# A change to a kernel

A Trainium2 kernel in raw Bass for eight cores. Each change is traced through the code before it is run; then its result is given, and at the end why.

## The inputs

From the reference program:

~~~python
kernel_name = 'mk_adj_resnorm_d2_adj_r2_579776'
_drawn_inputs = setup_inputs
def setup_inputs(seed: int=0):
    np.random.seed(seed)
    _w = jnp.asarray
    def _rec_inputs():
        import jax
        import jax.numpy as jnp
        _gk = jax.random.key(seed)
        x = 7.22e-05 + 1 * jax.random.normal(jax.random.fold_in(_gk, 1), (8, 1024, 256), jnp.float32)
        _w = (1.0 + jnp.arange(1024, dtype=jnp.float32)) ** (-0.5)
        _w = _w / _w.mean()
        _pij = jnp.clip(0.0078125 * _w[:, None] * _w[None, :], 0.0, 1.0)
        _a = jax.random.uniform(jax.random.fold_in(_gk, 2), (8, 1024, 1024)) < _pij
        _a = jnp.logical_or(_a, jnp.swapaxes(_a, -1, -2))
        _a = jnp.logical_or(_a, jnp.eye(1024, dtype=bool))
        _af = _a.astype(jnp.float32)
        _af = _af * jax.random.uniform(jax.random.fold_in(_gk, 3), (8, 1024, 1024), jnp.float32, 0.05, 1)
        adj = _af
        return (x, adj)
    x, adj = _rec_inputs()
    def _L0_gnn_setup():
        import jax, jax.numpy as jnp
        import numpy as np
        key = jax.random.key(seed)
        k1, k2, k3 = jax.random.split(key, 3)
        B, N, F, D = (8, 1024, 256, 256)
        x = jax.random.normal(k1, (B, N, F), dtype=jnp.float32)
        a = jax.random.uniform(k2, (B, N, N), dtype=jnp.float32)
        kernel = jax.random.normal(k3, (F, D), dtype=jnp.float32) * (1.0 / np.sqrt(F))
        return {'x': x, 'a': a, 'kernel': kernel}
    _L0_gnn_all = _L0_gnn_setup()
    _L0_gnn_in = {k: v for k, v in _L0_gnn_all.items() if k in ('kernel',)}
    del _L0_gnn_all
    def _L1_gnn_setup():
        import jax, jax.numpy as jnp
        import numpy as np
        EPS = 1e-06
        key = jax.random.key(seed)
        k1, k2, k3 = jax.random.split(key, 3)
        B, N, F, O = (8, 2048, 256, 256)
        x = jax.random.normal(k1, (B, N, F), dtype=jnp.float32)
        adj = jax.random.uniform(k2, (B, N, N), dtype=jnp.float32)
        W = jax.random.normal(k3, (O, 2 * F), dtype=jnp.float32) * (1.0 / np.sqrt(2 * F))
        return {'x': x, 'adj': adj, 'W': W}
    _L1_gnn_all = _L1_gnn_setup()
    _L1_gnn_in = {k: v for k, v in _L1_gnn_all.items() if k in ('W',)}
    del _L1_gnn_all
    return {'x': x, 'adj': adj, 'L0_gnn_kernel': _L0_gnn_in['kernel'], 'L1_gnn_W': _L1_gnn_in['W']}
def setup_inputs(seed=0):
    import zlib
    import numpy as np
    out = dict(_drawn_inputs(seed))
    spreads = {}
    factors = {}
    for name, (base, spread) in spreads.items():
        noise = np.random.default_rng([zlib.crc32(name.encode()), seed]).standard_normal(out[name].shape)
        drawn = base * np.exp(spread * noise) if base else spread * noise
        out[name] = jnp.asarray(drawn.astype(out[name].dtype))
    for name, factor in factors.items():
        out[name] = (out[name] * factor).astype(out[name].dtype)
    return out
~~~

## The kernel

This version passes the check below. Parts that the changes do not touch are left out, as marked.

~~~python
import concourse.bass as bass
from concourse import mybir
from contextlib import ExitStack
P = 128
def graph_layers(nc: bass.Bass, adjt: bass.AP, x: bass.AP, xt: bass.AP, k0: bass.AP, w1: bass.AP, out: bass.AP):
    fp32, fp16, bf16, u32 = mybir.dt.float32, mybir.dt.float16, mybir.dt.bfloat16, mybir.dt.uint32
    ALU = mybir.AluOpType
    ACT = mybir.ActivationFunctionType
    AX = mybir.AxisListType
    T = adjt.shape[0]
    F = x.shape[2]
    FT = F // P
    PIECES = xt.shape[0]
    PER = T // PIECES
# ... lines 15 to 24 stand in the diff
    WARM_UPS = 16
    assert T == 8 and PER == 2 and FT == 2
    OF_ADJ, OF_W, COLUMNS = [0, 1, 2, 4, 5, 6, 7, 8], 3, 9
    BATCHES = [(0, 1), (1, 1), (2, 1), (3, 2), (5, 1), (6, 1), (7, 2)]
    WA3, A67 = 3, 6
    BATCH_OF = [0, 1, 2, 3, 4, 5, 6, 6]
    ctx = ExitStack()
    with ctx:
        def sb(name, shape, dt=fp32):
            return ctx.enter_context(nc.sbuf_tensor(name, shape, dt))
        def ps(name):
            return ctx.enter_context(nc.psum_tensor(name, [P, 512], fp32))
        def sem(name):
            return ctx.enter_context(nc.semaphore(name))
        def sems(name, n):
# ... lines 40 to 46 stand in the diff
        x_in, x_up = sb("x_in", [P, T, F]), sb("x_up", [P, T, F])
# ... lines 48 to 67 stand in the diff
        agg_ps = [ps(f"agg_ps{i}") for i in range(3)]
# ... lines 69 to 75 stand in the diff
            return slice(PER * p, PER * (p + 1))
        def y_pair(p):
            return y_banks[p][:].rearrange("p (t f) -> p t f", t=PER)
        def half(h):
            return slice(h * F // 2, (h + 1) * F // 2)
        def last_bank(h):
            return agg1_ps[(T - 1 + h) % LATE]
# ... lines 83 to 97 stand in the diff
        tr_done, x1th_ready, x1tl_ready = sem("tr_done"), sem("x1th_ready"), sem("x1tl_ready")
        uz_done, u_ready, zh_ready, zl_ready = sem("uz_done"), sem("u_ready"), sem("zh_ready"), sem("zl_ready")
# ... lines 100 to 105 stand in the diff
        def _(sp):
            def load_xt(p):
# ... lines 108 to 129 stand in the diff
                sp.wait_ge(out_ready, end)
                sp.dma_start(out[:, first:end], res[:, first:end]).then_inc(stored, 16)
            sp.wait_ge(stored, 16 * len(STORES))
        @block.gpsimd
        def _(pool):
            nc.gpsimd.memset(ident[:], 0.0).then_inc(ident_zero, 1)
            pool.wait_ge(ident_zero, 1)
# ... lines 137 to 177 stand in the diff
            def project_y(p):
                pe.wait_ge(xt_loaded[p], 16)
                for t in range(PER):
                    for k in range(FT):
                        last = nc.tensor.matmul(y_pair(p)[:, t], xt_in[:, p, k, t * P:(t + 1) * P], k_in[:, k],
                                                start=(k == 0), stop=(k == FT - 1))
                last.then_inc(y_done, 1)
            def sum_rows(i):
                pe.wait_ge(abs_ready, i // PER + 1)
                for k in range(FT):
# ... lines 188 to 193 stand in the diff
                    if BATCH_OF[i] == b:
# ... lines 195 to 215 stand in the diff
            def high_y_low(i):
                for k in range(T):
                    if i == 0 and k % PER == 0:
                        pe.wait_ge(yl_ready, k // PER + 1)
                    nc.tensor.matmul(agg_ps[i % 3][:, 0:F], adj_block(adj_h, i, k), y_l[:, k], start=False, stop=False)
            def low_y_high(i):
                pe.wait_ge(adjl_ready, i + 1)
                for k in range(T):
                    last = nc.tensor.matmul(agg_ps[i % 3][:, 0:F + 1], adj_block(adj_l, i, k), y_h[:, k, 0:F + 1],
                                            start=False, stop=(k == T - 1))
                last.then_inc(agg0_done, 1)
            def aggregate1(i, first=0, end=T):
# ... lines 228 to 234 stand in the diff
                    else:
                        pe.wait_ge(v_ready, i - LATE + 1)
                for k in range(first, end):
                    if i < LATE:
                        pe.wait_ge(zl_ready, k + 1)
                    nc.tensor.matmul(bank[:, 0:F], adj_block(adj_h, i, k), z_h[:, k], start=(k == 0), stop=False)
                    nc.tensor.matmul(bank[:, 0:F], adj_block(adj_h, i, k), z_l[:, k], start=False, stop=False)
                    last = nc.tensor.matmul(bank[:, 0:F], adj_block(adj_l, i, k), z_h[:, k], start=False, stop=(k == T - 1))
                if end == T:
                    last.then_inc(agg1_done, 1)
            def aggregate1_last():
                i = T - 1
                for h in range(2):
                    bank = last_bank(h)[:, half(h)]
                    pe.wait_ge(v_ready, i + h - LATE + 1)
                    for k in range(T):
                        nc.tensor.matmul(bank, adj_block(adj_h, i, k), z_h[:, k, half(h)], start=(k == 0), stop=False)
                        nc.tensor.matmul(bank, adj_block(adj_h, i, k), z_l[:, k, half(h)], start=False, stop=False)
                        last = nc.tensor.matmul(bank, adj_block(adj_l, i, k), z_h[:, k, half(h)], start=False, stop=(k == T - 1))
                    last.then_inc(agg1_done, 1)
            def transpose_x1(i):
# ... lines 256 to 261 stand in the diff
            def project_uz(i):
                pe.wait_ge(x1tl_ready, i + 1)
# ... lines 264 to 277 stand in the diff
                nc.tensor.matmul(agg_ps[2][:, 0:2 * P], warm[:, 0:P], warm[:], start=True, stop=True)
            pe.wait_ge(k_loaded, 16)
# ... lines 280 to 300 stand in the diff
            high_y_high(1)
            high_y_low(1)
            low_y_high(1)
            sum_magnitudes(WA3)
            high_y_high(2)
# ... lines 306 to 361 stand in the diff
            def root(layer, i):
                act.wait_ge(moments_ready[layer], i + 1)
                if layer == 0:
                    act.wait_ge(eps0_ready, BATCH_OF[i] + 1)
                nc.scalar.activation(std[:, layer, i:i + 1], moments[:, layer, i, 1:2], ACT.Sqrt, bias=eps1[:] if layer else col(eps0, i),
                                     scale=1.0 if layer else 1.0 / X1_UP ** 2).then_inc(std_ready[layer], 1)
            def x1t_high(i):
# ... lines 369 to 375 stand in the diff
            def take_u(i):
                if i == 0:
                    act.wait_ge(inv_w_ready, 1)
                act.wait_ge(zl_ready, i + 1)
# ... lines 380 to 412 stand in the diff
            for i in range(T):
# ... lines 414 to 442 stand in the diff
                nc.vector.scalar_tensor_tensor(adj_l[:, i], adj_in[:, i], col(scale, OF_ADJ[i]), adj_h[:, i],
                                               ALU.mult, ALU.subtract).then_inc(adjl_ready, 1)
            def w_low():
                dve.wait_ge(wh_ready, 1)
                nc.vector.scalar_tensor_tensor(w_l[:], w_in[:], col(scale, OF_W), w_h[:], ALU.mult, ALU.subtract).then_inc(wl_ready, 1)
            def add_x(i):
                if i == 0:
                    dve.wait_ge(masked_ready, 1)
                dve.wait_ge(agg0_done, i + 1)
                dve.wait_ge(xup_ready, i + 1)
                nc.vector.scalar_tensor_tensor(pre0[:, i], agg_ps[i % 3][:, 0:F], col(masked, i), x_up[:, i], ALU.max, ALU.add).then_inc(pre0_ready, 1)
            def sums(layer, i):
                dve.wait_ge((pre0_ready, pre1_ready)[layer], i + 1)
# ... lines 456 to 460 left out
            def negate_mean(i):
                dve.wait_ge(moments_ready[0], i + 1)
                nc.vector.tensor_scalar(col(less_mean, i), moments[:, 0, i, 0:1], -1.0, None, ALU.mult).then_inc(less_ready, 1)
            def inverse_root(layer, i):
                dve.wait_ge(std_ready[layer], i + 1)
                nc.vector.reciprocal(rstd[:, layer, i:i + 1], std[:, layer, i:i + 1]).then_inc(rstd_ready[layer], 1)
            def norm1(i):
                dve.wait_ge(rstd_ready[1], i + 1)
                nc.vector.tensor_scalar(res[:, i], pre1[:, i % 2], moments[:, 1, i, 0:1], rstd[:, 1, i:i + 1], ALU.subtract, ALU.mult).then_inc(out_ready, 1)
            def keep_degree(i):
                dve.wait_ge(agg0_done, i + 1)
# ... lines 472 to 479 stand in the diff
            def norm0_first(i):
                add_x(i)
                keep_degree(i)
                sums(0, i)
                variance(0, i)
                negate_mean(i)
            def inverse_degrees():
                nc.vector.tensor_scalar(deg_q[:], col(scale, OF_W), Z_DOWN, None, ALU.mult).then_inc(deg_step, 1)
                for first, end in ((0, 3), (3, T)):
                    nc.vector.tensor_scalar(deg_least[:, first:end], scale[:, OF_ADJ[first]:OF_ADJ[end - 1] + 1], DEG_EPS, None, ALU.mult).then_inc(deg_step, 1)
                dve.wait_ge(deg_kept_ready, T)
                dve.wait_ge(deg_step, 3)
                nc.vector.tensor_tensor(deg[:], deg_kept[:], deg_least[:], ALU.max).then_inc(deg_step, 1)
                dve.wait_ge(deg_step, 4)
                nc.vector.tensor_scalar(deg_scaled[:], deg[:], deg_q[:], None, ALU.mult).then_inc(deg_step, 1)
                dve.wait_ge(deg_step, 5)
                nc.vector.reciprocal(rdeg[:], deg_scaled[:]).then_inc(rdeg_ready, 1)
            def divide(i):
# ... lines 498 to 501 left out
                nc.vector.scalar_tensor_tensor(v[:, i % 2], agg1_ps[i % LATE][:, 0:F], rdeg[:, i:i + 1], u[:, i],
                                               ALU.mult, ALU.add).then_inc(v_ready, 1)
            def residual(i):
                dve.wait_ge(v_ready, i + 1)
                nc.vector.scalar_tensor_tensor(pre1[:, i % 2], v[:, i % 2], 0.0, x1[:, i], ALU.max, ALU.add).then_inc(pre1_ready, 1)
            def divide_half(h):
                dve.wait_ge(u_ready, T)
                dve.wait_ge(agg1_done, T + h)
                nc.vector.scalar_tensor_tensor(v[:, (T - 1) % 2, half(h)], last_bank(h)[:, half(h)], rdeg[:, T - 1:T],
                                               u[:, T - 1, half(h)], ALU.mult, ALU.add).then_inc(v_ready, 1)
            def residual_half(h):
                dve.wait_ge(v_ready, T + h)
                nc.vector.scalar_tensor_tensor(pre1[:, (T - 1) % 2, half(h)], v[:, (T - 1) % 2, half(h)], 0.0, x1[:, T - 1, half(h)],
                                               ALU.max, ALU.add).then_inc(pre1_ready, 1)
# ... lines 516 to 617 stand in the diff
            sums(1, 0)
            for i in range(1, T - 2):
                divide(i)
                variance(1, i - 1)
                residual(i)
                inverse_root(1, i - 1)
                sums(1, i)
                norm1(i - 1)
            i, last = T - 2, T - 1
            variance(1, i - 1)
            inverse_root(1, i - 1)
# ... lines 629 to 635 left out
            inverse_root(1, i)
# ... lines 637 to 640 left out
            variance(1, last)
            norm1(i)
            inverse_root(1, last)
            norm1(last)
def kernel(x, adj, L0_gnn_kernel, L1_gnn_W):
    import numpy as np
    import concourse.bacc as bacc
    from concourse.bass_utils import run_bass_kernel_spmd
    x, adj, k0, w1 = (np.asarray(a) for a in (x, adj, L0_gnn_kernel, L1_gnn_W))
    B, N, F = x.shape
    T, FT = N // P, F // P
    PIECES = T // 2
    split = {
        "adjt": adj.reshape(B, T, P, T, P).transpose(0, 1, 4, 3, 2).reshape(B, T, P, T * P),
        "x": x.reshape(B, T, P, F).transpose(0, 2, 1, 3),
        "xt": x.reshape(B, PIECES, N // PIECES, FT, P).transpose(0, 1, 4, 3, 2),
    }
    shared = {
        "k0": k0.reshape(FT, P, F).transpose(1, 0, 2),
        "w1": w1.reshape(F, 2, FT, P).transpose(3, 2, 1, 0).reshape(P, FT, 2 * F),
# ... lines 661 to 665 left out
    out = nc.dram_tensor("out", (P, T, F), mybir.dt.float32, kind="ExternalOutput").ap()
    graph_layers(nc, aps["adjt"], aps["x"], aps["xt"], aps["k0"], aps["w1"], out)
    results = run_bass_kernel_spmd(nc, per_core, core_ids=list(range(B))).results
    return np.stack([r["out"].transpose(1, 0, 2).reshape(N, F) for r in results])
~~~

## The check

Each version is built for the chip and then run in the instruction-level simulator with its race detector on. The run must end, and the outputs must be finite and agree with the reference within bounds. A version can fail by a data race, a semaphore race, a deadlock, NaN or inf, wrong values, a read of memory that it has not written, or a refusal by the build. The simulator fills memory that was never written with NaN and refuses most reads of bytes that still belong to an earlier tile.

## Change 1, to the kernel above

~~~diff
--- before.py
+++ after.py
@@ -15,10 +15,10 @@
     N = T * P
     LN_EPS = 1e-5
     DEG_EPS = 1e-6
-    TOP = 2.0 ** 14
+    DOWN = 2.0 ** -13
     LEAST = 2.0 ** -20
+    LEAST_Y = 2.0 ** -10
     EXPONENT = 0x7F800000
-    Y_TOP = 2.0 ** 5
     X1_UP = 2.0 ** 11
     Z_DOWN = 2.0 ** -19
     MASKED = 2.0 ** 40
@@ -40,7 +40,8 @@
             return [sem(f"{name}{i}") for i in range(n)]
         warm = sb("warm", [P, 2 * P], fp16)
         ident = sb("ident", [P, P])
-        ones = sb("ones", [P, P], bf16)
+        ones = sb("ones", [P, 1], bf16)
+        down, least, least_y = sb("down", [P, P], bf16), sb("least", [P, 2], bf16), sb("least_y", [P, 1], bf16)
         ones_row = sb("ones_row", [1, P])
         k_in, w_in = sb("k_in", [P, FT, F]), sb("w_in", [P, FT, 2 * F])
         xt_in, xt_abs = sb("xt_in", [P, PIECES, FT, PER * P]), sb("xt_abs", [P, PIECES, FT, PER * P], bf16)
@@ -48,20 +49,20 @@
         adj_in = sb("adj_in", [P, T, N])
         adj_h, adj_l = sb("adj_h", [P, T, N], fp16), sb("adj_l", [P, T, N], fp16)
         w_h, w_l = sb("w_h", [P, FT, 2 * F], fp16), sb("w_l", [P, FT, 2 * F], fp16)
+        y = sb("y", [P, T, F])
         y_h, y_l = sb("y_h", [P, T, F + 2], fp16), sb("y_l", [P, T, F], fp16)
         z_h, z_l = sb("z_h", [P, T, F], fp16), sb("z_l", [P, T, F], fp16)
         pre0, x1 = sb("pre0", [P, T, F]), sb("x1", [P, T, F])
-        x1t_h, x1t_l = sb("x1t_h", [P, 2, FT, P], fp16), sb("x1t_l", [P, 2, FT, P], fp16)
+        x1t_h, x1t_l = sb("x1t_h", [P, T, FT, P], fp16), sb("x1t_l", [P, T, FT, P], fp16)
         u, v, pre1, res = sb("u", [P, T, F]), sb("v", [P, 2, F]), sb("pre1", [P, 2, F]), sb("res", [P, T, F])
         stats, moments = sb("stats", [P, 2, T, 6]), sb("moments", [P, 2, T, 2])
         last_stats = sb("last_stats", [P, 2, 6])
         std, rstd, less_mean = sb("std", [P, 2, T]), sb("rstd", [P, 2, T]), sb("less_mean", [P, T])
         eps1, root_first = sb("eps1", [P, 1]), sb("root_first", [P, 1])
-        k_mag, x_mags, x_mag = sb("k_mag", [P, 1]), sb("x_mags", [P, PIECES]), sb("x_mag", [P, 1])
-        k_top, k_row, x_top = sb("k_top", [1, 1]), sb("k_row", [1, P]), sb("x_top", [1, 1])
-        y_raw, y_s, masked = sb("y_raw", [P, 1]), sb("y_s", [P, 1]), sb("masked", [P, T])
+        k_mag, k_top, k_row, k_down = sb("k_mag", [P, 1]), sb("k_top", [1, 1]), sb("k_row", [1, P]), sb("k_down", [P, P], bf16)
+        x_sums, y_s, masked = sb("x_sums", [P, PIECES], bf16), sb("y_s", [P, 1]), sb("masked", [P, T])
         mag = sb("mag", [P, COLUMNS], bf16)
-        raw_inv, scale, inv_w = sb("raw_inv", [P, COLUMNS]), sb("scale", [P, COLUMNS]), sb("inv_w", [P, 1])
+        scale, inv_w = sb("scale", [P, COLUMNS]), sb("inv_w", [P, 1])
         up, eps0 = sb("up", [P, T]), sb("eps0", [P, T])
         deg, deg_least, deg_q = sb("deg", [P, T]), sb("deg_least", [P, T]), sb("deg_q", [P, 1])
         deg_kept, deg_scaled, rdeg = sb("deg_kept", [P, T]), sb("deg_scaled", [P, T]), sb("rdeg", [P, T])
@@ -69,7 +70,7 @@
         sum_ps = ps("sum_ps")
         tr_ps, uz_ps = [ps(f"tr_ps{i}") for i in range(2)], [ps(f"uz_ps{i}") for i in range(2)]
         y_banks = uz_ps + tr_ps
-        k_top_ps, x_top_ps, y_top_ps, mask_ps = agg_ps[0], agg_ps[1], sum_ps, agg_ps[2]
+        k_ps, y_sum_ps, mask_ps = agg_ps[0], agg_ps[1], agg_ps[2]
         agg1_ps = [sum_ps, agg_ps[2], agg_ps[0], agg_ps[1]]
         LATE = len(agg1_ps)
         def pair(p):
@@ -83,15 +84,15 @@
         def col(tile, c):
             return tile[:, c:c + 1]
         k_loaded, w_loaded, stored = sem("k_loaded"), sem("w_loaded"), sem("stored")
-        xt_loaded, adj_loaded, x_loaded = sems("xt_loaded", PIECES), sems("adj_loaded", T), sems("x_loaded", 2)
+        xt_loaded, adj_loaded, x_loaded = sems("xt_loaded", PIECES), sems("adj_loaded", T), sems("x_loaded", 3)
         warm_ready, ident_zero, ident_ready, consts = sem("warm_ready"), sem("ident_zero"), sem("ident_ready"), sem("consts")
         k_mag_ready, k_top_done, k_top_ready, k_row_ready = sem("k_mag_ready"), sem("k_top_done"), sem("k_top_ready"), sem("k_row_ready")
-        x_mags_ready, x_mag_ready, x_top_done, x_top_ready = sem("x_mags_ready"), sem("x_mag_ready"), sem("x_top_done"), sem("x_top_ready")
-        y_top_done, y_raw_ready, ys_ready = sem("y_top_done"), sem("y_raw_ready"), sem("ys_ready")
+        k_all_done, k_down_ready, y_sum_done, ys_ready = sem("k_all_done"), sem("k_down_ready"), sem("y_sum_done"), sem("ys_ready")
+        yf_ready = sems("yf_ready", PIECES)
         abs_ready, mask_done, masked_ready = sem("abs_ready"), sem("mask_done"), sem("masked_ready")
         mag_ready, w_mag_ready = sems("mag_ready", T), sem("w_mag_ready")
-        sum_done, raw_ready, scale_ready, up_ready = (sems(n, len(BATCHES)) for n in ("sum_done", "raw_ready", "scale_ready", "up_ready"))
-        eps0_ready, xup_ready, inv_w_ready = sem("eps0_ready"), sem("xup_ready"), sem("inv_w_ready")
+        sum_done, scale_ready = sems("sum_done", len(BATCHES)), sems("scale_ready", len(BATCHES))
+        up_ready, eps0_ready, xup_ready, inv_w_ready = sem("up_ready"), sem("eps0_ready"), sem("xup_ready"), sem("inv_w_ready")
         y_done, yh_ready, yl_ready = sem("y_done"), sem("yh_ready"), sem("yl_ready")
         adjh_ready, adjl_ready, wh_ready, wl_ready = sem("adjh_ready"), sem("adjl_ready"), sem("wh_ready"), sem("wl_ready")
         agg0_done, pre0_ready, less_ready, x1_ready = sem("agg0_done"), sem("pre0_ready"), sem("less_ready"), sem("x1_ready")
@@ -100,6 +101,8 @@
         deg_kept_ready, deg_step, rdeg_ready = sem("deg_kept_ready"), sem("deg_step"), sem("rdeg_ready")
         agg1_done, v_ready, pre1_ready, out_ready = sem("agg1_done"), sem("v_ready"), sem("pre1_ready"), sem("out_ready")
         stats_ready, moments_ready, std_ready, rstd_ready = (sems(n, 2) for n in ("stats_ready", "moments_ready", "std_ready", "rstd_ready"))
+        X_PARTS = [(0, 2), (2, 4), (4, T)]
+        X_PART_OF = [0, 0, 1, 1, 2, 2, 2, 2]
         STORES = [(0, T // 2), (T // 2, T - 2), (T - 2, T - 1), (T - 1, T)]
         block = ctx.enter_context(nc.Block())
         @block.sync
@@ -108,22 +111,22 @@
                 sp.dma_start(xt_in[:, p], xt[p]).then_inc(xt_loaded[p], 16)
             def load_adj(i):
                 sp.dma_start(adj_in[:, i], adjt[i]).then_inc(adj_loaded[i], 16)
-            def load_x(h):
-                at = slice(h * T // 2, (h + 1) * T // 2)
-                sp.dma_start(x_in[:, at], x[:, at]).then_inc(x_loaded[h], 16)
+            def load_x(part):
+                first, end = X_PARTS[part]
+                sp.dma_start(x_in[:, first:end], x[:, first:end]).then_inc(x_loaded[part], 16)
             sp.dma_start(k_in[:], k0).then_inc(k_loaded, 16)
-            for p in range(PIECES - 1):
+            for p in range(PIECES):
                 load_xt(p)
             load_adj(0)
-            load_xt(PIECES - 1)
             load_adj(1)
+            load_x(0)
             load_adj(2)
-            load_x(0)
+            sp.dma_start(w_in[:], w1).then_inc(w_loaded, 16)
             load_adj(3)
-            sp.dma_start(w_in[:], w1).then_inc(w_loaded, 16)
+            load_x(1)
             load_adj(4)
             load_adj(5)
-            load_x(1)
+            load_x(2)
             load_adj(6)
             load_adj(7)
             for first, end in STORES:
@@ -137,41 +140,47 @@
             nc.gpsimd.affine_select(out=ident[:], in_=ident[:], compare_op=ALU.not_equal, fill=1.0, base=0,
                                     pattern=[[-1, P]], channel_multiplier=1).then_inc(ident_ready, 1)
             nc.gpsimd.memset(ones_row[:], 1.0).then_inc(consts, 1)
+            nc.gpsimd.memset(eps1[:], LN_EPS * X1_UP ** 2).then_inc(consts, 1)
+            nc.gpsimd.memset(down[:], DOWN).then_inc(consts, 1)
+            nc.gpsimd.memset(least[:], LEAST / P).then_inc(consts, 1)
+            nc.gpsimd.memset(least_y[:], LEAST_Y / P).then_inc(consts, 1)
             nc.gpsimd.memset(ones[:], 1.0).then_inc(consts, 1)
             nc.gpsimd.memset(y_h[:, :, F:F + 2], 1.0).then_inc(consts, 1)
-            nc.gpsimd.memset(eps1[:], LN_EPS * X1_UP ** 2).then_inc(consts, 1)
+            def y_high(p):
+                pool.wait_ge(ys_ready, 1)
+                pool.wait_ge(yf_ready[p], 1)
+                nc.gpsimd.tensor_scalar(y_h[:, pair(p), 0:F], y[:, pair(p)], y_s[:], 1.0, ALU.mult, ALU.mult).then_inc(yh_ready, 1)
             def adj_high(i):
                 pool.wait_ge(scale_ready[BATCH_OF[i]], 1)
                 nc.gpsimd.tensor_scalar(adj_h[:, i], adj_in[:, i], col(scale, OF_ADJ[i]), 1.0, ALU.mult, ALU.mult).then_inc(adjh_ready, 1)
             def x_scaled(i):
-                pool.wait_ge(x_loaded[i * 2 // T], 16)
-                pool.wait_ge(up_ready[BATCH_OF[i]], 1)
+                nc.gpsimd.tensor_scalar(col(up, i), col(scale, OF_ADJ[i]), y_s[:], 1.0, ALU.mult, ALU.mult).then_inc(up_ready, 1)
+                pool.wait_ge(x_loaded[X_PART_OF[i]], 16)
+                pool.wait_ge(up_ready, i + 1)
                 nc.gpsimd.tensor_scalar(x_up[:, i], x_in[:, i], col(up, i), 1.0, ALU.mult, ALU.mult).then_inc(xup_ready, 1)
+                nc.gpsimd.tensor_scalar(col(eps0, i), col(up, i), col(up, i), LN_EPS / X1_UP ** 2, ALU.mult, ALU.mult).then_inc(eps0_ready, 1)
             def norm0(i):
                 pool.wait_ge(rstd_ready[0], i + 1)
                 pool.wait_ge(less_ready, i + 1)
                 nc.gpsimd.tensor_scalar(x1[:, i], pre0[:, i], col(less_mean, i), rstd[:, 0, i:i + 1], ALU.add, ALU.mult).then_inc(x1_ready, 1)
-            for i in range(3):
+            y_high(0)
+            y_high(1)
+            adj_high(0)
+            y_high(2)
+            y_high(3)
+            x_scaled(0)
+            adj_high(1)
+            x_scaled(1)
+            for i in range(2, T - 2):
                 adj_high(i)
-            x_scaled(0)
-            x_scaled(1)
-            adj_high(3)
-            x_scaled(2)
-            norm0(0)
-            x_scaled(3)
-            adj_high(4)
-            norm0(1)
-            adj_high(5)
-            norm0(2)
-            x_scaled(4)
-            adj_high(6)
-            norm0(3)
-            x_scaled(5)
-            adj_high(7)
-            norm0(4)
-            x_scaled(6)
-            x_scaled(7)
-            for i in range(5, T):
+                x_scaled(i)
+                norm0(i - 2)
+            adj_high(T - 2)
+            adj_high(T - 1)
+            x_scaled(T - 2)
+            norm0(T - 4)
+            x_scaled(T - 1)
+            for i in range(T - 3, T):
                 norm0(i)
         @block.tensor
         def _(pe):
@@ -188,6 +197,9 @@
                     last = nc.tensor.matmul(mask_ps[:, i:i + 1], xt_abs[:, i // PER, k, i % PER * P:(i % PER + 1) * P], ones[:, 0:1],
                                             start=(k == 0), stop=(k == FT - 1))
                 last.then_inc(mask_done, 1)
+            def sum_x(p):
+                pe.wait_ge(abs_ready, p + 1)
+                nc.tensor.matmul(y_sum_ps[:, 0:1], k_down[:], x_sums[:, p:p + 1], start=(p == 0), stop=False)
             def sum_magnitudes(b):
                 first, count = BATCHES[b]
                 for i in range(T):
@@ -195,21 +207,21 @@
                         pe.wait_ge(mag_ready[i], 1)
                 if b == WA3:
                     pe.wait_ge(w_mag_ready, 1)
-                if b == 0:
-                    pe.wait_ge(y_raw_ready, 1)
-                else:
-                    pe.wait_ge(raw_ready[b - 1], 1)
-                nc.tensor.matmul(sum_ps[:, first:first + count], ones[:], mag[:, first:first + count], start=True, stop=True).then_inc(sum_done[b], 1)
+                if b > 0:
+                    pe.wait_ge(scale_ready[b - 1], 1)
+                nc.tensor.matmul(sum_ps[:, first:first + count], down[:], mag[:, first:first + count], start=True, stop=False)
+                nc.tensor.matmul(sum_ps[:, first:first + count], down[:], least[:, 0:count], start=False, stop=True).then_inc(sum_done[b], 1)
             def adj_block(part, i, k):
                 return part[:, i, k * P:(k + 1) * P]
-            def high_y_high(i):
-                pe.wait_ge(adjh_ready, i + 1)
-                if i == 2:
-                    pe.wait_ge(masked_ready, 1)
-                if i >= 3:
-                    pe.wait_ge(pre0_ready, i - 2)
-                    pe.wait_ge(deg_kept_ready, i - 2)
-                for k in range(T):
+            def high_y_high(i, first=0, end=T):
+                if first == 0:
+                    pe.wait_ge(adjh_ready, i + 1)
+                    if i == 2:
+                        pe.wait_ge(masked_ready, 1)
+                    if i >= 3:
+                        pe.wait_ge(pre0_ready, i - 2)
+                        pe.wait_ge(deg_kept_ready, i - 2)
+                for k in range(first, end):
                     if i == 0 and k % PER == 0:
                         pe.wait_ge(yh_ready, k // PER + 1)
                     nc.tensor.matmul(agg_ps[i % 3][:, 0:F + 1], adj_block(adj_h, i, k), y_h[:, k, 0:F + 1], start=(k == 0), stop=False)
@@ -228,7 +240,7 @@
                 bank = agg1_ps[i % LATE]
                 if first == 0:
                     if i == 0:
-                        pe.wait_ge(raw_ready[A67], 1)
+                        pe.wait_ge(scale_ready[A67], 1)
                     elif i < LATE:
                         pe.wait_ge(pre0_ready, i + 5)
                         pe.wait_ge(deg_kept_ready, i + 5)
@@ -256,6 +268,8 @@
                 pe.wait_ge(x1_ready, i + 1)
                 if i >= 2:
                     pe.wait_ge(x1tl_ready, i - 1)
+                else:
+                    pe.wait_ge(yf_ready[2 + i], 1)
                 for k in range(FT):
                     last = nc.tensor.transpose(tr_ps[i % 2][:, k * P:(k + 1) * P], x1[:, i, k * P:(k + 1) * P], ident[:])
                 last.then_inc(tr_done, 1)
@@ -264,14 +278,16 @@
                 if i >= 2:
                     pe.wait_ge(u_ready, i - 1)
                     pe.wait_ge(zl_ready, i - 1)
+                else:
+                    pe.wait_ge(yf_ready[i], 1)
                 pe.wait_ge(wh_ready, 1)
                 for k in range(FT):
-                    nc.tensor.matmul(uz_ps[i % 2][:], x1t_h[:, i % 2, k], w_h[:, k], start=(k == 0), stop=False)
-                    nc.tensor.matmul(uz_ps[i % 2][:], x1t_l[:, i % 2, k], w_h[:, k], start=False, stop=False)
+                    nc.tensor.matmul(uz_ps[i % 2][:], x1t_h[:, i, k], w_h[:, k], start=(k == 0), stop=False)
+                    nc.tensor.matmul(uz_ps[i % 2][:], x1t_l[:, i, k], w_h[:, k], start=False, stop=False)
                 if i == 0:
                     pe.wait_ge(wl_ready, 1)
                 for k in range(FT):
-                    last = nc.tensor.matmul(uz_ps[i % 2][:], x1t_h[:, i % 2, k], w_l[:, k], start=False, stop=(k == FT - 1))
+                    last = nc.tensor.matmul(uz_ps[i % 2][:], x1t_h[:, i, k], w_l[:, k], start=False, stop=(k == FT - 1))
                 last.then_inc(uz_done, 1)
             pe.wait_ge(warm_ready, 1)
             for _ in range(WARM_UPS):
@@ -280,21 +296,23 @@
             project_y(0)
             pe.wait_ge(ident_ready, 1)
             pe.wait_ge(k_mag_ready, 1)
-            nc.tensor.transpose(k_top_ps[0:1, 0:P], k_mag[:], ident[:]).then_inc(k_top_done, 1)
+            nc.tensor.transpose(k_ps[0:1, 0:P], k_mag[:], ident[:]).then_inc(k_top_done, 1)
             project_y(1)
+            pe.wait_ge(consts, 7)
+            pe.wait_ge(k_row_ready, 1)
+            nc.tensor.matmul(k_ps[:, P:2 * P], ones_row[:], k_row[:], start=True, stop=True).then_inc(k_all_done, 1)
             project_y(2)
+            pe.wait_ge(k_down_ready, 1)
+            for p in range(PIECES):
+                sum_x(p)
+            nc.tensor.matmul(y_sum_ps[:, 0:1], down[:], least_y[:], start=False, stop=True).then_inc(y_sum_done, 1)
             project_y(3)
-            pe.wait_ge(x_mag_ready, 1)
-            nc.tensor.transpose(x_top_ps[0:1, 0:P], x_mag[:], ident[:]).then_inc(x_top_done, 1)
-            pe.wait_ge(consts, 4)
             for i in range(T):
                 sum_rows(i)
-            pe.wait_ge(k_row_ready, 1)
-            pe.wait_ge(x_top_ready, 1)
-            nc.tensor.matmul(y_top_ps[:, 0:1], k_row[:], x_top[:], start=True, stop=True).then_inc(y_top_done, 1)
             sum_magnitudes(0)
-            high_y_high(0)
+            high_y_high(0, 0, PER)
             sum_magnitudes(1)
+            high_y_high(0, PER, T)
             high_y_low(0)
             low_y_high(0)
             sum_magnitudes(2)
@@ -306,56 +324,47 @@
             high_y_low(2)
             transpose_x1(0)
             low_y_high(2)
-            sum_magnitudes(4)
-            high_y_high(3)
-            project_uz(0)
-            high_y_low(3)
-            transpose_x1(1)
-            low_y_high(3)
-            sum_magnitudes(5)
-            high_y_high(4)
-            project_uz(1)
-            high_y_low(4)
-            transpose_x1(2)
-            low_y_high(4)
-            sum_magnitudes(A67)
-            for i in range(5, T):
+            for i in range(3, T):
+                if i + 1 <= A67:
+                    sum_magnitudes(i + 1)
                 high_y_high(i)
                 project_uz(i - 3)
                 high_y_low(i)
                 transpose_x1(i - 2)
                 low_y_high(i)
+            aggregate1(0, 0, 5)
             project_uz(T - 3)
             transpose_x1(T - 2)
-            aggregate1(0, 0, 5)
+            aggregate1(1, 0, 5)
             project_uz(T - 2)
             transpose_x1(T - 1)
-            aggregate1(1, 0, 6)
-            aggregate1(0, 5, 6)
+            aggregate1(0, 5, 7)
+            aggregate1(1, 5, 7)
             project_uz(T - 1)
-            aggregate1(2, 0, 6)
-            aggregate1(3, 0, 6)
-            for k in range(T - 2, T):
-                for i in range(2):
-                    aggregate1(i, k, k + 1)
-            aggregate1(2, T - 2, T)
-            aggregate1(3, T - 2, T)
-            for i in range(4, T - 1):
+            aggregate1(2, 0, 7)
+            aggregate1(3, 0, 7)
+            for i in range(LATE):
+                aggregate1(i, T - 1, T)
+            for i in range(LATE, T - 1):
                 aggregate1(i)
             aggregate1_last()
         @block.scalar
         def _(act):
             def abs_x(p):
                 act.wait_ge(xt_loaded[p], 16)
-                nc.scalar.activation(xt_abs[:, p], xt_in[:, p], ACT.Abs).then_inc(abs_ready, 1)
+                with nc.allow_low_precision("a bound from above that only sets a power of two"):
+                    nc.scalar.activation(xt_abs[:, p], xt_in[:, p], ACT.Abs, accum_out=x_sums[:, p:p + 1]).then_inc(abs_ready, 1)
             def abs_adj(i):
                 act.wait_ge(adj_loaded[i], 16)
                 with nc.allow_low_precision("a bound from above that only sets a power of two"):
                     nc.scalar.activation(adj_l[:, i].bitcast(bf16), adj_in[:, i], ACT.Abs, accum_out=col(mag, OF_ADJ[i])).then_inc(mag_ready[i], 1)
-            def y_high(p):
-                act.wait_ge(ys_ready, 1)
+            def abs_w():
+                act.wait_ge(w_loaded, 16)
+                with nc.allow_low_precision("a bound from above that only sets a power of two"):
+                    nc.scalar.activation(w_l[:].bitcast(bf16), w_in[:], ACT.Abs, accum_out=col(mag, OF_W)).then_inc(w_mag_ready, 1)
+            def keep_y(p):
                 act.wait_ge(y_done, p + 1)
-                nc.scalar.activation(y_h[:, pair(p), 0:F], y_pair(p), ACT.Copy, scale=y_s[:]).then_inc(yh_ready, 1)
+                nc.scalar.activation(y[:, pair(p)], y_pair(p), ACT.Copy).then_inc(yf_ready[p], 1)
             def w_high():
                 act.wait_ge(scale_ready[WA3], 1)
                 nc.scalar.activation(w_h[:], w_in[:], ACT.Copy, scale=col(scale, OF_W)).then_inc(wh_ready, 1)
@@ -369,7 +378,7 @@
                 act.wait_ge(tr_done, i + 1)
                 if i >= 2:
                     act.wait_ge(uz_done, i - 1)
-                nc.scalar.activation(x1t_h[:, i % 2].rearrange("p k m -> p (k m)"), tr_ps[i % 2][:, 0:F], ACT.Copy).then_inc(x1th_ready, 1)
+                nc.scalar.activation(x1t_h[:, i].rearrange("p k m -> p (k m)"), tr_ps[i % 2][:, 0:F], ACT.Copy).then_inc(x1th_ready, 1)
             def take_z(i):
                 act.wait_ge(uz_done, i + 1)
                 nc.scalar.activation(z_h[:, i], uz_ps[i % 2][:, F:2 * F], ACT.Copy, scale=Z_DOWN).then_inc(zh_ready, 1)
@@ -380,33 +389,43 @@
                 nc.scalar.activation(u[:, i], uz_ps[i % 2][:, 0:F], ACT.Copy, scale=inv_w[:]).then_inc(u_ready, 1)
             act.wait_ge(consts, 4)
             nc.scalar.activation(root_first[:], eps1[:], ACT.Sqrt)
-            for p in range(PIECES - 1):
-                abs_x(p)
+            abs_x(0)
+            abs_x(1)
+            keep_y(0)
+            abs_x(2)
+            abs_x(3)
             abs_adj(0)
-            abs_x(PIECES - 1)
-            for p in range(PIECES):
-                y_high(p)
+            abs_adj(1)
             abs_adj(2)
+            abs_w()
             abs_adj(3)
-            abs_adj(4)
             root(0, 0)
             w_high()
+            abs_adj(4)
             x1t_high(0)
+            root(0, 1)
             abs_adj(5)
-            root(0, 1)
+            take_z(0)
             x1t_high(1)
-            take_z(0)
+            take_u(0)
             abs_adj(6)
             root(0, 2)
+            abs_adj(7)
+            take_z(1)
+            root(0, 3)
             x1t_high(2)
-            take_u(0)
-            take_z(1)
-            abs_adj(7)
-            for i in range(3, T):
-                root(0, i)
-                x1t_high(i)
-                take_u(i - 2)
-                take_z(i - 1)
+            take_u(1)
+            for i in range(5, T):
+                root(0, i - 1)
+                take_z(i - 3)
+                x1t_high(i - 2)
+                take_u(i - 3)
+            root(0, T - 1)
+            take_z(T - 3)
+            x1t_high(T - 2)
+            take_u(T - 3)
+            take_z(T - 2)
+            x1t_high(T - 1)
             take_u(T - 2)
             take_z(T - 1)
             take_u(T - 1)
@@ -414,29 +433,17 @@
                 root(1, i)
         @block.vector
         def _(dve):
-            def raw_inverse(b):
+            def set_scale(b):
                 first, count = BATCHES[b]
                 dve.wait_ge(sum_done[b], 1)
-                nc.vector.tensor_scalar(raw_inv[:, first:first + count].bitcast(u32), sum_ps[:, first:first + count].bitcast(u32), EXPONENT, EXPONENT,
-                                        ALU.bitwise_and, ALU.bitwise_xor).then_inc(raw_ready[b], 1)
-            def bounded(b):
-                first, count = BATCHES[b]
-                dve.wait_ge(raw_ready[b], 1)
-                nc.vector.tensor_scalar(scale[:, first:first + count], raw_inv[:, first:first + count], 2.0 / LEAST, TOP / 2, ALU.min, ALU.mult).then_inc(scale_ready[b], 1)
-            def scaled_up(b):
-                tiles = [i for i in range(T) if BATCH_OF[i] == b]
-                first, end = tiles[0], tiles[-1] + 1
-                dve.wait_ge(scale_ready[b], 1)
-                nc.vector.tensor_scalar(up[:, first:end], scale[:, OF_ADJ[first]:OF_ADJ[end - 1] + 1], y_s[:], None, ALU.mult).then_inc(up_ready[b], 1)
-            def eps_up(b):
-                tiles = [i for i in range(T) if BATCH_OF[i] == b]
-                first, end = tiles[0], tiles[-1] + 1
-                dve.wait_ge(up_ready[b], 1)
-                nc.vector.scalar_tensor_tensor(eps0[:, first:end], up[:, first:end], LN_EPS / X1_UP ** 2, up[:, first:end],
-                                               ALU.mult, ALU.mult).then_inc(eps0_ready, 1)
+                nc.vector.tensor_scalar(scale[:, first:first + count].bitcast(u32), sum_ps[:, first:first + count].bitcast(u32), EXPONENT, EXPONENT,
+                                        ALU.bitwise_and, ALU.bitwise_xor).then_inc(scale_ready[b], 1)
+            def keep_y(p):
+                dve.wait_ge(y_done, p + 1)
+                nc.vector.tensor_copy(y[:, pair(p)], y_pair(p)).then_inc(yf_ready[p], 1)
             def y_low(p):
                 dve.wait_ge(yh_ready, p + 1)
-                nc.vector.scalar_tensor_tensor(y_l[:, pair(p)], y_pair(p), y_s[:], y_h[:, pair(p), 0:F],
+                nc.vector.scalar_tensor_tensor(y_l[:, pair(p)], y[:, pair(p)], y_s[:], y_h[:, pair(p), 0:F],
                                                ALU.mult, ALU.subtract).then_inc(yl_ready, 1)
             def adj_low(i):
                 dve.wait_ge(adjh_ready, i + 1)
@@ -472,8 +479,8 @@
                 nc.vector.tensor_copy(deg_kept[:, i:i + 1], agg_ps[i % 3][:, F:F + 1]).then_inc(deg_kept_ready, 1)
             def x1t_low(i):
                 dve.wait_ge(x1th_ready, i + 1)
-                nc.vector.tensor_tensor(x1t_l[:, i % 2].rearrange("p k m -> p (k m)"), tr_ps[i % 2][:, 0:F],
-                                        x1t_h[:, i % 2].rearrange("p k m -> p (k m)"), ALU.subtract).then_inc(x1tl_ready, 1)
+                nc.vector.tensor_tensor(x1t_l[:, i].rearrange("p k m -> p (k m)"), tr_ps[i % 2][:, 0:F],
+                                        x1t_h[:, i].rearrange("p k m -> p (k m)"), ALU.subtract).then_inc(x1tl_ready, 1)
             def z_low(i):
                 dve.wait_ge(zh_ready, i + 1)
                 nc.vector.scalar_tensor_tensor(z_l[:, i], uz_ps[i % 2][:, F:2 * F], Z_DOWN, z_h[:, i], ALU.mult, ALU.subtract).then_inc(zl_ready, 1)
@@ -516,102 +523,59 @@
             def sums_half(h):
                 dve.wait_ge(pre1_ready, T + h)
                 nc.vector.bn_stats(last_stats[:, h], pre1[:, (T - 1) % 2, half(h)]).then_inc(stats_ready[1], 1)
-            def largest_x(p):
-                dve.wait_ge(xt_loaded[p], 16)
-                nc.vector.tensor_reduce(x_mags[:, p:p + 1], xt_in[:, p], AX.XY, ALU.max, apply_absolute_value=True).then_inc(x_mags_ready, 1)
             nc.vector.memset(warm[:], 0.0).then_inc(warm_ready, 1)
             dve.wait_ge(k_loaded, 16)
             nc.vector.tensor_reduce(k_mag[:], k_in[:], AX.XY, ALU.max, apply_absolute_value=True).then_inc(k_mag_ready, 1)
-            largest_x(0)
-            largest_x(1)
             dve.wait_ge(k_top_done, 1)
-            nc.vector.tensor_reduce(k_top[:], k_top_ps[0:1, 0:P], AX.X, ALU.max).then_inc(k_top_ready, 1)
+            nc.vector.tensor_reduce(k_top[:], k_ps[0:1, 0:P], AX.X, ALU.max).then_inc(k_top_ready, 1)
             dve.wait_ge(k_top_ready, 1)
             dve.wait_ge(consts, 1)
             nc.vector.tensor_scalar(k_row[:], ones_row[:], k_top[:], None, ALU.mult).then_inc(k_row_ready, 1)
-            largest_x(2)
-            largest_x(3)
-            dve.wait_ge(x_mags_ready, PIECES)
-            nc.vector.tensor_reduce(x_mag[:], x_mags[:], AX.X, ALU.max).then_inc(x_mag_ready, 1)
-            dve.wait_ge(x_top_done, 1)
-            nc.vector.tensor_reduce(x_top[:], x_top_ps[0:1, 0:P], AX.X, ALU.max).then_inc(x_top_ready, 1)
-            dve.wait_ge(y_top_done, 1)
-            nc.vector.tensor_scalar(y_raw[:].bitcast(u32), y_top_ps[:, 0:1].bitcast(u32), EXPONENT, EXPONENT,
-                                    ALU.bitwise_and, ALU.bitwise_xor).then_inc(y_raw_ready, 1)
-            dve.wait_ge(y_raw_ready, 1)
-            nc.vector.tensor_scalar(y_s[:], y_raw[:], 2.0 / LEAST, Y_TOP, ALU.min, ALU.mult).then_inc(ys_ready, 1)
-            raw_inverse(0)
-            bounded(0)
-            dve.wait_ge(adj_loaded[1], 16)
-            with nc.allow_low_precision("a bound from above that only sets a power of two"):
-                nc.vector.tensor_reduce(col(mag, OF_ADJ[1]), adj_in[:, 1], AX.X, ALU.max, apply_absolute_value=True).then_inc(mag_ready[1], 1)
+            dve.wait_ge(k_all_done, 1)
+            nc.vector.tensor_scalar(k_down[:], k_ps[:, P:2 * P], DOWN, None, ALU.mult).then_inc(k_down_ready, 1)
+            keep_y(1)
+            keep_y(2)
+            dve.wait_ge(y_sum_done, 1)
+            nc.vector.tensor_scalar(y_s[:].bitcast(u32), y_sum_ps[:, 0:1].bitcast(u32), EXPONENT, EXPONENT,
+                                    ALU.bitwise_and, ALU.bitwise_xor).then_inc(ys_ready, 1)
             y_low(0)
+            set_scale(0)
+            keep_y(3)
             y_low(1)
-            raw_inverse(1)
-            bounded(1)
+            dve.wait_ge(mask_done, T)
+            nc.vector.tensor_scalar(masked[:], mask_ps[:, 0:T], 0.0, MASKED, ALU.is_le, ALU.mult).then_inc(masked_ready, 1)
+            adj_low(0)
+            set_scale(1)
             y_low(2)
             y_low(3)
-            adj_low(0)
-            dve.wait_ge(mask_done, T)
-            nc.vector.tensor_scalar(masked[:], mask_ps[:, 0:T], 0.0, MASKED, ALU.is_le, ALU.mult).then_inc(masked_ready, 1)
-            dve.wait_ge(ys_ready, 1)
-            scaled_up(0)
-            scaled_up(1)
-            eps_up(0)
-            eps_up(1)
-            raw_inverse(2)
-            bounded(2)
             adj_low(1)
-            scaled_up(2)
-            eps_up(2)
+            set_scale(2)
             norm0_first(0)
-            dve.wait_ge(w_loaded, 16)
-            with nc.allow_low_precision("a bound from above that only sets a power of two"):
-                nc.vector.tensor_reduce(col(mag, OF_W), w_in[:], AX.XY, ALU.max, apply_absolute_value=True).then_inc(w_mag_ready, 1)
             adj_low(2)
+            set_scale(WA3)
             inverse_root(0, 0)
-            raw_inverse(WA3)
-            bounded(WA3)
             norm0_first(1)
-            scaled_up(WA3)
-            eps_up(WA3)
-            inverse_root(0, 1)
-            adj_low(3)
-            x1t_low(0)
             w_low()
             nc.vector.reciprocal(inv_w[:], col(scale, OF_W)).then_inc(inv_w_ready, 1)
-            raw_inverse(4)
-            bounded(4)
-            norm0_first(2)
-            scaled_up(4)
-            eps_up(4)
-            inverse_root(0, 2)
-            x1t_low(1)
-            z_low(0)
-            adj_low(4)
-            raw_inverse(5)
-            bounded(5)
-            norm0_first(3)
-            scaled_up(5)
-            eps_up(5)
-            inverse_root(0, 3)
-            x1t_low(2)
-            z_low(1)
-            adj_low(5)
-            raw_inverse(A67)
-            bounded(A67)
-            scaled_up(A67)
-            eps_up(A67)
-            for i in range(4, T):
-                norm0_first(i)
-                if i + 2 < T:
-                    adj_low(i + 2)
-                inverse_root(0, i)
-                x1t_low(i - 1)
-                z_low(i - 2)
+            x1t_low(0)
+            adj_low(3)
+            inverse_root(0, 1)
+            for i in range(3, T):
+                if i + 1 <= A67:
+                    set_scale(i + 1)
+                norm0_first(i - 1)
+                if i + 1 < T:
+                    adj_low(i + 1)
+                inverse_root(0, i - 1)
+                z_low(i - 3)
+                x1t_low(i - 2)
+            norm0_first(T - 1)
+            inverse_root(0, T - 1)
+            z_low(T - 3)
+            x1t_low(T - 2)
+            inverse_degrees()
+            z_low(T - 2)
             x1t_low(T - 1)
-            z_low(T - 2)
-            inverse_degrees()
             z_low(T - 1)
             divide(0)
             residual(0)
~~~

### Trace

1. Hunks in order.
- Constants: `DOWN`, `LEAST_Y` added; `TOP`, `Y_TOP` removed.
- SBUF: `ones` is [P,1]; `down`, `least`, `least_y`, `y`, `k_down`, `x_sums` are new; `x1t_h/l` grow from 2 to T slots; raw inverses removed.
- PSUM names: `k_ps`, `y_sum_ps`, `mask_ps` are agg_ps[0], [1], [2].
- Semaphores: `raw_ready` removed; `up_ready` is single; `yf_ready[4]`, `k_all_done`, `k_down_ready`, `y_sum_done` are new; `x_loaded` has 3.
- SP: loads reordered, x in three parts.
- Pool: seven counted constants; y_high, up and eps0 move here; order rewritten.
- PE: `sum_x`, a second matmul in `sum_magnitudes`, split `high_y_high(0)`, new layer 1 order.
- ACT: accumulating `abs_x`, `abs_w`, `keep_y`; order rewritten.
- DVE: `set_scale`, `keep_y`; order rewritten.

2. Scales. The xor of the exponent gives 2^(1-E). Before, that was multiplied by TOP/2 = 2^13; now the sum is multiplied by 2^-13 through `down`, giving 2^(14-E0) both ways. The floor is 128 * 2^-13 * 2^-20/128 = 2^-33, so the scale tops out at 2^34 = 2^14/2^-20. The arithmetic agrees. W now uses a sum near 4600, so its scale is about 4 and z_h about 2^-6; z_l then has subnormal spacing 2^-24, a relative error near 2^-19. Small.

3. y_s. `k_ps[:, P:2 * P]` holds k_top everywhere, `k_down` is k_top * 2^-13, and total |x| is about 209000. With k_top about 0.3 the sum is about 7.6, so y_s is about 0.5. fp16 halves hold y near 0.5 well. All operands of that PSUM group are bf16; K=128 matches.

4. Constants. The Pool counts are ones_row 1, eps1 2, down 3, least 4, least_y 5, ones 6, y_h 7. ACT needs eps1 and waits 4; PE waits 7 before `ones_row`, `down`, `ones` are used. DVE waits 1 for ones_row. Covered.

5. Banks early on. agg_ps[0]: DVE reads k_top before `k_row_ready`, which PE awaits before its second write; `k_down_ready` closes the next read. agg_ps[1]: DVE's y_s read gives `ys_ready`, Pool awaits it in `y_high`, and PE awaits `yh_ready` in `high_y_high(0)` before touching agg_ps[1]. sum_ps: `pe.wait_ge(scale_ready[b - 1], 1)` keeps PE off the bank until DVE has read. y banks: uz_ps[i] awaits `yf_ready[i]`, tr_ps[i] awaits `yf_ready[2 + i]`, which are pairs i and 2+i of `uz_ps + tr_ps`.

6. Could root(0, 7) read eps0[7] too early? It waits `eps0_ready` for `BATCH_OF[7] + 1` = 7, while eps0[7] is the eighth increment. `xup_ready` 8 precedes that eps0 instruction, so it does not help. ACT, however, ran x1t_high(5) before, which waits tr_done 6; PE's transpose_x1(5) waits x1_ready 6; norm0(5) follows x_scaled(7) on Pool. Each Q7 core is strict FIFO, and norm0(5) completes only when all cores have finished it. The read is ordered by that longer route.

7. Opening order. DVE: keep_y(1), keep_y(2), y_s, y_low(0) (Pool y_high(0) needs ys_ready and ACT's keep_y(0)), set_scale(0), keep_y(3), y_low(1). Pool: y_high(0), y_high(1), adj_high(0), y_high(2), y_high(3). PE: sum_magnitudes(0), k=0,1 of tile 0 with yh_ready 1, sum_magnitudes(1), then k=2..7 with yh_ready 2, 3, 4. DVE set_scale(1) needs sum_done[1], which PE issues before any yl_ready wait. No cycle there.

8. Tiles 1 and 2. DVE adj_low(1), set_scale(2), norm0_first(0), adj_low(2), set_scale(3). PE reaches sum_magnitudes(3) after low_y_high(1) with adjl_ready 2. ACT has abs_adj(0..3) and abs_w done, then root(0, 0) gives std_ready[0] = 1. DVE inverse_root(0, 0) proceeds, Pool norm0(0) gives x1_ready 1, PE transposes tile 0, ACT x1t_high(0), then root(0, 1) gives std_ready[0] = 2. DVE norm0_first(1), w_low, inv_w, x1t_low(0), adj_low(3), inverse_root(0, 1) all go through.

9. First trip of the DVE loop, i = 3. Its order is set_scale(4), norm0_first(2), adj_low(4), inverse_root(0, 2), z_low(0), x1t_low(1). ACT after root(0, 1) runs abs_adj(5), take_z(0), x1t_high(1), take_u(0), abs_adj(6), root(0, 2). Does each side get what it waits for?
- take_u(0) has `act.wait_ge(zl_ready, i + 1)`, that is zl_ready 1. The only increment of zl_ready is in `z_low`, and z_low(0) is its first call.
- z_low(0) sits behind inverse_root(0, 2), whose line is `dve.wait_ge(std_ready[layer], i + 1)`, that is std_ready[0] 3.
- std_ready[0] is incremented only in `root`. Before take_u(0), ACT has called root(0, 0) and root(0, 1): value 2. The third, root(0, 2), stands behind take_u(0).

10. So ACT waits at take_u(0) for DVE's z_low(0), and DVE waits at inverse_root(0, 2) for ACT's root(0, 2). Each sequencer stops at its wait, so later items cannot pass. Before the change, root(0, 2) preceded take_u(0) on ACT, which kept the pair acyclic. No timing avoids the cycle.

11. Reachability of the standstill. PE at i = 3: sum_magnitudes(4) needs mag_ready[4], given by abs_adj(4) earlier. project_uz(0) needs x1tl_ready 1, wh_ready and wl_ready, all given. transpose_x1(1) needs x1_ready 2 from norm0(1), with rstd_ready[0] 2. So take_z(0) and x1t_high(1) pass and ACT does arrive at take_u(0).

12. Remaining places, briefly. SBUF sums to roughly 170 KiB against about 208 KiB usable. PSUM holds 3 + 1 + 2 + 2 = 8 banks. Scratch writes of `adj_l[1]` and `w_l` precede their real writers through the scale chain. Pool touches only SBUF operands.

13. Weighing. The eps0 count is off by one but ordered. The ACT–DVE cycle is certain on every schedule and comes before any output is stored. The forecast is a deadlock between take_u(0) and inverse_root(0, 2).

Verdict before the run: it deadlocks (chance of passing: 3 in 100).

### Result

The version deadlocked.

~~~text
DeadlockException: Deadlock detected!
simulate(): machine quiescent with 12 timeline(s) still parked — deadlock:
  Core 0: DVE waits for ACT, ACT waits for DVE.
  Core 0: DVE is stuck at I-1114 (Reciprocal, kernel.py:473): std_ready0 (Sem193) is 2 and must be >= 3. ACT I-940 (Activation, kernel.py:375) would add 1, but comes 3 instructions after I-935, where ACT is stuck; 5 more instructions would add to it.
  Core 0: ACT is stuck at I-935 (Activation, kernel.py:389): zl_ready (Sem181) is 0 and must be >= 1. DVE I-1116 (TensorScalarPtr, kernel.py:486) would add 1, but comes 1 instruction after I-1114, where DVE is stuck; 7 more instructions would add to it.
  Core 0: SP is stuck at I-70 (DMACopy, kernel.py:134): out_ready (Sem188) is 0 and must be >= 4. DVE I-1250 (TensorScalarPtr, kernel.py:476) would add 1, but comes 73 instructions after I-1114, where DVE is stuck; 7 more instructions would add to it.
  Core 0: PE is stuck at I-434 (EventSemaphore, just before kernel.py:285): x1tl_ready (Sem177) is 1 and must be >= 2. DVE I
~~~

## Trying a fix

Step 9 found it: the message's DVE stop, std_ready0 at 2 needing 3, is inverse_root(0, 2); its ACT stop, zl_ready at 0 needing 1, is the misplaced take_u(0). It must follow root(0, 2). Step 6's short eps0_ready count for root(0, 7) is mended too.

~~~diff
--- before.py
+++ after.py
@@ -372,5 +372,5 @@
                 act.wait_ge(moments_ready[layer], i + 1)
                 if layer == 0:
-                    act.wait_ge(eps0_ready, BATCH_OF[i] + 1)
+                    act.wait_ge(eps0_ready, i + 1)
                 nc.scalar.activation(std[:, layer, i:i + 1], moments[:, layer, i, 1:2], ACT.Sqrt, bias=eps1[:] if layer else col(eps0, i),
                                      scale=1.0 if layer else 1.0 / X1_UP ** 2).then_inc(std_ready[layer], 1)
@@ -408,7 +408,7 @@
             take_z(0)
             x1t_high(1)
-            take_u(0)
             abs_adj(6)
             root(0, 2)
+            take_u(0)
             abs_adj(7)
             take_z(1)
~~~

root(0, 2) needs only norm0_first(2) and the third eps0, neither of which needs u[0]. Then inverse_root(0, 2), z_low(0) and take_u(0) follow. project_uz(2) is the first to need u_ready 1 and comes later. The loop and tail keep each root and take_z ahead of its take_u. The eighth eps0 precedes norm0(5) on Pool, so the stricter count adds no cycle. A race or a value error that the standstill hid remains the main risk. Chance of passing: 86 in 100.

The patched version passed the check.

The run confirms that the reordered ACT calls cure the standstill, and the check met no further fault in the version with both edits; the patched version was not run on a chip. It gives up only the early `take_u(0)`, which now follows `abs_adj(6)` and `root(0, 2)`. The `eps0_ready` hunk was not tested alone, so its need is not proven: by step 6 the read was already ordered. The printed lines show no other place to mend.

## Why change 1 failed

The deciding rule comes from the code: each engine passes its waits in program order, and each missing increment lies behind the other engine's wait. Before the change DVE also placed `inverse_root(0, 2)` before `z_low(0)`, but ACT ran `root(0, 2)` before `take_u(0)`, which kept the order acyclic. A chip would hang too; the Trainium skill's "Debugging Trainium Hangs" names unsatisfiable semaphore waits as a cause. Not run there.

The trace in hindsight. The forecast was right, and for the real cause. Steps 9 and 10 decided it, and the stop at I-935 bears out step 11's claim that ACT reaches `take_u(0)`.

Step 6's shortfall came with the change from one `eps0_ready` increment per batch to one per tile. The read stayed ordered by the route through `norm0(5)`, which Pool runs after `x_scaled(7)`. The patched version waits for `i + 1` instead, so `root(0, 7)` no longer rests on that route. The deadlock itself settles nothing about that count, and neither does the passing run, which had both edits.

To carry over. When the instruction order of two engines that feed each other is rewritten, write both sequences side by side. For each wait, check that its increment is not queued behind a wait on the other engine that needs a later item of this one, above all in hand-written trips before a regular loop.
